# A change to a kernel

A Trainium2 kernel in raw Bass. Each change is traced through the code before it is run; then its result is given, and at the end why.

## The inputs

From the reference program:

~~~python
kernel_name = 'mk_cond_seq_d1_seqx_r2_fb3a59'
~~~

The reference program's inputs, by name, type and shape:

~~~text
x: float32 [4, 1024, 512]
cond_1024: float32 [4, 512]
mask_BxS_bk1: bool [4, 1024]
L0_cond_qkv_w: float32 [1536, 512]
L0_cond_qkv_b: float32 [1536]
L0_cond_proj_w: float32 [512, 512]
L0_cond_proj_b: float32 [512]
L0_cond_fc1_w: float32 [2048, 512]
L0_cond_fc1_b: float32 [2048]
L0_cond_fc2_w: float32 [512, 2048]
L0_cond_fc2_b: float32 [512]
L0_cond_ada_w: float32 [3072, 512]
L0_cond_ada_b: float32 [3072]
~~~

## The kernel

This version passes the check below. Parts that the changes do not touch are left out, as marked.

~~~python
from contextlib import ExitStack
import concourse.bass as bass
from concourse import mybir
F32 = mybir.dt.float32
F32R = mybir.dt.float32r
U8 = mybir.dt.uint8
ALU = mybir.AluOpType
ACT = mybir.ActivationFunctionType
AX_X = mybir.AxisListType.X
B, S, C = 4, 1024, 512
HEADS, HD, HIDDEN = 16, 32, 2048
EPS = 1e-6
P = 128
KT = C // P
TT = S // P
G = C // P
HG = HEADS // G
JT = HIDDEN // G // P
N = 512
HALVES = S // N
# ... lines 21 to 23 left out
MAX_ROW = STACK + 1
# ... lines 25 to 30 left out
Q_PAIR, K_PAIR, V_PAIR = 2, 0, 1
# ... lines 32 to 48 left out
def fillers(n, with_mlp):
    if with_mlp:
        values = [("v", half, k) for half in range(HALVES) for k in range(KT)]
        paired = [("fc2", tt, term) for terms in ((0, 1), (2,)) for tt in range(2) for term in terms]
        slots = list(enumerate(values + paired + [("fc2", tt, term) for tt in range(2, TT) for term in range(3)]))
# ... lines 54 to 60 left out
        for index, (what, half) in enumerate(groups):
# ... lines 62 to 109 left out
def block_kernel(nc, x, cond_t, mask, wqkv, wproj, wfc1, wfc2, proj_b, fc2_b, ada_wt, ada_bt, ada_bg, out):
# ... lines 111 to 113 left out
    with ExitStack() as ctx:
        def sb(name, shape, dt=F32):
            return ctx.enter_context(nc.sbuf_tensor(name, shape, dt))
        def sem(name):
            return ctx.enter_context(nc.semaphore(name))
# ... lines 119 to 122 left out
        mlp_acc = sb("mlp_acc", [P, TT, C])
# ... lines 124 to 159 left out
        ctx.enter_context(nc.sbuf_tensor("h2_region", [P, 2 * KT * S], F32))
# ... lines 161 to 167 left out
        u_hi, u_lo = (u_hi0, u_hi1, u_hi2, u_hi3), (u_lo0, u_lo1, u_lo2, u_lo3)
        ctx.enter_context(nc.sbuf_tensor("big_region", [P, 2 * HG * S], F32))
# ... lines 170 to 173 left out
        ctx.enter_context(nc.sbuf_tensor("w_hi_region", [P, FC1_W], F32))
# ... lines 175 to 179 left out
        ctx.enter_context(nc.sbuf_tensor("w_lo_region", [P, FC1_W + JT], F32))
        (qkv_lo,), (qkv_in,) = in_turn([("qkv_lo", [P, QKV_W], F32R)], [("qkv_in", [P, QKV_W + 3], F32)])
        ctx.enter_context(nc.sbuf_tensor("qkv_region", [P, QKV_W + 3], F32))
        (q_st,), (w2_hi, w2_lo), (_, w2_in) = in_turn(
            [("q_st", [P, HG, S], F32R)],
            [("w2_hi", [P, FC2_W], F32R), ("w2_lo", [P, FC2_W], F32R)],
            [("w2_room", [P, FC2_W], F32R), ("w2_in", [P, FC2_W], F32)],
        )
        ctx.enter_context(nc.sbuf_tensor("q_region", [P, HG * S], F32))
# ... lines 189 to 193 left out
        ctx.enter_context(nc.sbuf_tensor("attn_region", [P, S], F32))
        pair = [ctx.enter_context(nc.psum_tensor(f"pair{i}", [P, S], F32)) for i in range(3)]
        tail = ctx.enter_context(nc.psum_tensor("tail", [P, S], F32))
# ... lines 197 to 219 left out
        even_out = [sem("even1_out"), sem("even2_out")]
# ... lines 221 to 226 left out
        even_split = [sem("h1_even_split"), sem("h2_even_split")]
        odd_split = [sem("h1_odd_split"), sem("h2_odd_split")]
        even_low = [sem("h1_even_low"), sem("h2_even_low")]
        odd_low = [sem("h1_odd_low"), sem("h2_odd_low")]
# ... lines 231 to 274 left out
        proj_full = sem("proj_full")
        proj_added = sem("proj_added")
# ... lines 277 to 283 left out
        u_last_hi = sem("u_last_hi")
        fc2_full = sem("fc2_full")
        fc2_added = sem("fc2_added")
        block = ctx.enter_context(nc.Block())
        def token_tiles(part):
            return slice(0, TT) if part is None else slice(part * TT // 2, (part + 1) * TT // 2)
        def row_block(dram, b):
            return dram[bass.ds(b, 1)].rearrange("o (t p) c -> p (o t) c", p=P)
        ada_late = mlp_acc[:, :, :].rearrange("p (i k) c -> p i k c", i=2)
        def ada(i):
            return ada_late[:, i - 3] if i in (3, 4) else ada_w[:, {0: 0, 1: 1, 2: 2, 5: 3}[i]]
        def stacks(n):
            return (alt_q, alt_k) if isinstance(n, int) and n < G and n % 2 else (q_st, k_st)
        def tail_place(half):
            return tail[:, half * N:(half + 1) * N]
        def norm_place(which, t):
            if which == 1 and t < TT // 2:
                return (tail, pair[Q_PAIR])[t // 2], (t % 2) * N
            return (pair[K_PAIR], pair[V_PAIR])[t % 2], (t // 2 % 2) * N
        def proj_place(tt, at_boundary):
            if at_boundary:
                return (pair[V_PAIR], pair[K_PAIR], tail, pair[V_PAIR])[tt // 2][:, (tt % 2) * N:(tt % 2 + 1) * N]
# ... lines 306 to 313 stand in the diff
        def place(units, what, i):
            return pair[units.index((what, i)) % 3]
        late_row = P // 2
        turns = ((max_cols, max_rows, slice(0, 2 * EARLY_TILES)), (max_cols, max_rows, slice(late_row, late_row + 2 * (TILES - EARLY_TILES))),
                 (den_cols, den_rows, slice(0, 2 * TILES)))
        def at(dram, i):
            return dram[bass.ds(i, 1)].rearrange("o p c -> (o p) c")
        def loops(eng, step):
            for g in range(G - 1):
                step(g, g, None, 0)
            step(G - 1, G - 1, None, 0, ln1=1)
            def batch(b, ln1):
                step(b * G, 0, b * G - G, b, ln2=b - 1)
                with eng.Fori(1, G - 1) as g:
                    step(b * G + g, g, b * G + g - G, b)
                step(b * G + G - 1, G - 1, b * G - 1, b, ln1=ln1, fin=b - 1)
            for b in range(1, B - 1):
                batch(b, b + 1)
            batch(B - 1, None)
        @block.sync
        def _(sp):
# ... lines 335 to 345 left out
            def stack_rows(src, st, part, h, loaded):
                sp.dma_start(st[part * HD:(part + 1) * HD, h, :].bitcast(F32),
                             src[h * HD:(h + 1) * HD, :].bitcast(F32)).then_inc(loaded[h], 16)
# ... lines 349 to 389 left out
            def lone_step(n, ln1):
                if n == 0:
# ... lines 392 to 395 left out
                    sp.wait_ge(even_low[0], TT // 2)
                    sp.wait_ge(odd_low[0], TT // 2)
# ... lines 398 to 423 left out
                if n == G - 1:
                    load_fc1(0, 0)
                    sp.wait_ge(ada_done, 6)
                    sp.dma_start(mlp_acc[:, :, :], fc2_b.broadcast_to((P, TT, C))).then_inc(mlp_acc_loaded, 16)
            def step(n, g, m, b, ln1=None, ln2=None, fin=None):
# ... lines 429 to 433 left out
                if ln2 is not None:
                    sp.wait_ge(proj_added, TT * G * b)
# ... lines 436 to 454 left out
                if ln1 is not None:
                    sp.wait_ge(even_low[0], TT // 2 * (ln1 + 1))
                    sp.wait_ge(odd_low[0], TT // 2 * (ln1 + 1))
# ... lines 458 to 462 left out
                if ln2 is not None and not last_batch:
                    sp.wait_ge(even_low[1], TT // 2 * b)
                    sp.wait_ge(odd_low[1], TT // 2 * b)
                    sp.dma_start(x_next[:, :, :], row_block(x, b + 1)).then_inc(x_loaded, 16)
                if fin is not None:
                    sp.wait_ge(final_ready, b)
                    sp.dma_start(row_block(out, fin), mlp_acc[:, :, :]).then_inc(out_stored, 16)
                    sp.wait_ge(out_stored, 16 * b)
                    sp.dma_start(mlp_acc[:, :, :], fc2_b.broadcast_to((P, TT, C))).then_inc(mlp_acc_loaded, 16)
# ... lines 472 to 484 left out
            for first, end in LAST_STORES:
                sp.wait_ge(final_ready, B - 1 + end)
                sp.dma_start(row_block(out, B - 1)[:, first:end, :], mlp_acc[:, first:end, :]).then_inc(out_stored, 16)
# ... lines 488 to 499 left out
        def _(pool):
# ... lines 501 to 514 left out
            def split_low(part, m, alone=False):
                hi, lo, raw = fc_weights(part, alone)
                for c in range(JT):
                    cols = slice(c * N, (c + 1) * N)
                    pool.wait_ge(w_hi_ready, 2 * JT * m + JT * part + c + 1)
                    nc.gpsimd.tensor_tensor(lo[:, cols], raw[:, cols], hi[:, cols].bitcast(F32), ALU.subtract).then_inc(w_ready, 1)
            def norm_low(which, b, tiles):
                for t in tiles:
                    pool.wait_ge(even_split[which], TT // 2 * b + t // 2 + 1)
                    cols = slice(t * P, (t + 1) * P)
                    nc.gpsimd.tensor_tensor(lows[which][:, :, cols], x_next[:, t, :].rearrange("p (k c) -> p k c", c=P),
                                            highs[which][:, :, cols].bitcast(F32), ALU.subtract).then_inc(even_low[which], 1)
            def qkv_low(chunk):
                cols = slice(chunk * N, (chunk + 1) * N)
                return nc.gpsimd.tensor_tensor(qkv_lo[:, cols], qkv_in[:, cols], qkv_hi[:, cols].bitcast(F32), ALU.subtract)
# ... lines 530 to 552 left out
            def finish(b):
                pool.wait_ge(x1_again, 32 * b)
                pool.wait_ge(fc2_added, TT * G * b)
                for t in range(TT):
                    done = nc.gpsimd.tensor_tensor(mlp_acc[:, t, :], mlp_acc[:, t, :], row2[:, :], ALU.mult)
                done.then_inc(mlp_gated, 1)
                pool.wait_ge(mlp_gated, b)
                for t in range(TT):
                    done = nc.gpsimd.tensor_tensor(mlp_acc[:, t, :], mlp_acc[:, t, :], x_next[:, t, :], ALU.add)
# ... lines 562 to 610 left out
            split_low(1, m, alone=True)
            with pool.Fori(1, G) as g:
                m = g + (B - 1) * G
                split_low(0, m, alone=True)
                split_low(1, m, alone=True)
        def norm_evacuate(eng_is_act, which, b, t):
            for k in range(KT):
                src, o = norm_place(which, t)
                src = src[:, o + k * P:o + (k + 1) * P]
                dst = x_next[:, t, k * P:(k + 1) * P] if eng_is_act else src
                sh = mod[:, 2 * KT * which + k:2 * KT * which + k + 1]
                sc = mod[:, 2 * KT * which + KT + k:2 * KT * which + KT + k + 1]
                if eng_is_act:
                    done = nc.scalar.activation(dst, src, ACT.Identity, bias=sh, scale=sc)
                else:
                    done = nc.vector.tensor_scalar(dst, src, sc, sh, ALU.mult, ALU.add)
            done.then_inc((odd_out if t % 2 else even_out)[which], 1)
        @block.scalar
        def _(act):
# ... lines 630 to 645 left out
                    for t in range(TT)[token_tiles(part)]:
                        nc.scalar.activation(x_next[:, t, :], attn_acc[:, t, :], ACT.Identity, bias=shift[:, t:t + 1],
                                             scale=rstd[:, t:t + 1]).then_inc(norm_ready[1], 1)
                    if part == 0:
                        even_high(1, b, (0, 2))
            def even_high(which, b, tiles):
                for t in tiles:
                    evacuate(which, b, t)
                    act.wait_ge(even_out[which], TT // 2 * b + t // 2 + 1)
                    nc.scalar.activation(highs[which][:, :, t * P:(t + 1) * P],
                                         x_next[:, t, :].rearrange("p (k c) -> p k c", c=P), ACT.Copy).then_inc(even_split[which], 1)
            def gelus(m, alone=False, more=False, n=None, ln1=None, mask_b=None):
                for i in range(JT * HALVES):
                    j, half = i % JT, i // JT
                    act.wait_ge(fc1_full, JT * HALVES * m + i + 1)
                    if i == 1 and not alone:
                        for h in range(HG):
                            act.wait_ge(q_loaded[h], 16 * 3 * (n + 1))
                    if i == 2 and not alone:
                        act.wait_ge(k_lo_ready, n + 1)
# ... lines 666 to 672 stand in the diff
                    nc.scalar.activation(src, src, ACT.Gelu_apprx_tanh, bias=bias).then_inc(u_hi_ready, 1)
                    if ln1 is not None and i in EVEN1_AFTER:
                        even_high(0, ln1, (EVEN1_AFTER[i],))
                    if more and i == V_SPLIT_AFTER:
                        v_weights_high(n + 1)
                    c = i - (1 if alone else JT + 1)
                    if 0 <= c < (JT if alone else 2 if mask_b is None else 0):
                        fc2_high(m, c, alone)
                    if mask_b is not None and i == 0:
                        mask_rows_of_head(mask_b, 0)
            def v_weights_high(n):
                act.wait_ge(wqkv_loaded, 16 * (n + 1))
                nc.scalar.activation(qkv_hi[:, 2 * N:3 * N], qkv_in[:, 2 * N:3 * N], ACT.Copy).then_inc(v_w_hi_ready, 1)
            def fc1_high(m):
                act.wait_ge(raw_loaded, 16 * (m + 1))
                for c in range(JT):
                    cols = slice(c * N, (c + 1) * N)
                    nc.scalar.activation(w_hi[:, cols], w_in[:, cols], ACT.Copy).then_inc(w_hi_ready, 1)
            def mask_rows_of_head(b, h):
                act.wait_ge(mask_loaded, 16 * (b + 1))
# ... lines 693 to 695 left out
            def fc2_high(m, c, alone=False):
                hi, _, raw = fc_weights(1, alone)
                cols = slice(c * N, (c + 1) * N)
                act.wait_ge(chunk_loaded[c], 16 * (m + 1))
                nc.scalar.activation(hi[:, cols], raw[:, cols], ACT.Copy).then_inc(w_hi_ready, 1)
# ... lines 701 to 715 left out
            def lone_start(n, ln1):
# ... lines 717 to 725 left out
                nc.scalar.activation(v_tok[:, :, :].rearrange("p t c -> p (t c)"), pair[V_PAIR][:, :], ACT.Copy).then_inc(v_ready, 1)
# ... lines 727 to 734 left out
            def step(n, g, m, b, ln1=None, ln2=None, fin=None):
# ... lines 736 to 758 left out
                for t in range(TILES):
# ... lines 760 to 763 left out
                    dst = place(units, "score", t)
                    act.wait_ge(neg_max_ready, TILES * n + t + 1)
                    nc.scalar.activation(dst[:, :], dst[:, :], ACT.Exp, bias=neg_max[:, t:t + 1],
# ... lines 767 to 785 left out
            gelus((B - 1) * G, alone=True)
            with act.Fori(1, G) as g:
                m = g + (B - 1) * G
                fc1_high(m)
                gelus(m, alone=True)
        @block.vector
        def _(dve):
# ... lines 793 to 801 left out
            def modulation(which):
                vecs = slice(2 * KT * which, 2 * KT * (which + 1))
                for b in range(B):
                    last = nc.vector.tensor_tensor(mod_all[:, b, vecs],
                                                   tail[:, 0:NMOD * B].rearrange("p (f b) -> p b f", b=B)[:, b, vecs],
                                                   ada_bias[:, vecs], ALU.add)
                last.then_inc(mod_step, 1)
# ... lines 809 to 818 left out
            def pick_mod(which, b, part=None):
                if not known(b, 0):
                    dve.wait_ge(even_out[which], TT // 2 * b)
# ... lines 822 to 825 left out
            def variance1(b):
                dve.wait_ge(x_loaded, 16 * b + 16)
                for t in range(TT):
                    last = nc.vector.bn_stats(bn6[:, t, :], x_next[:, t, :])
                last.then_inc(norm_step, 1)
                dve.wait_ge(norm_step, 3 * b + 1)
                for t in range(TT):
                    last = nc.vector.bn_aggr(mean_var[:, t, :], bn6[:, t, :])
                last.then_inc(var_ready[0], 1)
# ... lines 835 to 844 left out
            def add_and_variance2(n, b, part):
# ... lines 846 to 848 left out
                for i, t in enumerate(ts):
                    add_projection(ts[i + 1:i + 2], n, b, True)
                    dve.wait_ge(proj_added, TT * n + t + 1)
                    last = nc.vector.bn_stats(bn6[:, t, :], attn_acc[:, t, :])
                last.then_inc(norm2_stats, 1)
                dve.wait_ge(norm2_stats, 2 * b + part + 1)
                pick_mod(1, b, part)
                for t in ts:
                    last = nc.vector.bn_aggr(mean_var[:, t, :], bn6[:, t, :])
                last.then_inc(var_ready[1], 1)
            def scale_and_shift2(b, part):
                ts = token_tiles(part)
                index = 2 * b + part
                dve.wait_ge(std_ready[1], index + 1)
                nc.vector.reciprocal(rstd[:, ts], std[:, ts]).then_inc(norm2_rstd, 1)
                dve.wait_ge(norm2_rstd, index + 1)
                nc.vector.scalar_tensor_tensor(out=shift[:, ts], in0=mean_var[:, ts, 0], scalar=-1.0, in1=rstd[:, ts],
                                               op0=ALU.mult, op1=ALU.mult).then_inc(norm2_shift, 1)
            def last_projection_and_norm2(n, b):
                add_and_variance2(n, b, 0)
                add_projection((TT // 2,), n, b, True)
                scale_and_shift2(b, 0)
                add_and_variance2(n, b, 1)
            def odd_high(which, b, tiles):
                def full(t):
                    src, o = norm_place(which, t)
                    return src[:, o:o + N].rearrange("p (k c) -> p k c", c=P)
                for t in tiles:
                    dve.wait_ge(norm_t[which], TT * b + t + 1)
                    norm_evacuate(False, which, b, t)
                for t in tiles:
                    dve.wait_ge(odd_out[which], TT // 2 * b + t // 2 + 1)
                    nc.vector.tensor_copy(highs[which][:, :, t * P:(t + 1) * P], full(t)).then_inc(odd_split[which], 1)
                for t in tiles:
                    cols = slice(t * P, (t + 1) * P)
                    dve.wait_ge(odd_split[which], TT // 2 * b + t // 2 + 1)
                    nc.vector.tensor_tensor(lows[which][:, :, cols], full(t), highs[which][:, :, cols].bitcast(F32),
                                            ALU.subtract).then_inc(odd_low[which], 1)
            def odd_h2(b, tiles):
                dve.wait_ge(mod_ready[1], 2 * b + 2)
                odd_high(1, b, tiles)
            def qk_weights_high(n):
                dve.wait_ge(wqkv_loaded, 16 * n + 16)
                nc.vector.tensor_scalar(qkv_in[:, 0:N], qkv_in[:, 0:N], SCALE, None, ALU.mult)
                nc.vector.tensor_scalar(qkv_in[:, QKV_W:QKV_W + 1], qkv_in[:, QKV_W:QKV_W + 1], SCALE, None, ALU.mult).then_inc(wq_scaled, 1)
                nc.vector.tensor_copy(qkv_hi[:, N:2 * N], qkv_in[:, N:2 * N])
                dve.wait_ge(wq_scaled, n + 1)
                nc.vector.tensor_copy(qkv_hi[:, 0:N], qkv_in[:, 0:N]).then_inc(qk_w_hi_ready, 1)
            def v_weights_high(n):
                nc.vector.tensor_copy(qkv_hi[:, 2 * N:3 * N], qkv_in[:, 2 * N:3 * N]).then_inc(v_w_hi_ready, 1)
            variance1(0)
            normalize1(0)
            qk_weights_high(0)
            v_weights_high(0)
            dve.wait_ge(ada_done, 2)
            modulation(0)
            pick_mod(0, 0)
            dve.wait_ge(mod_ready[0], 1)
            odd_high(0, 0, (1, 3))
            odd_high(0, 0, (5, 7))
# ... lines 909 to 926 stand in the diff
            def add_projection(tiles, n, b, at_boundary=False, beside_scores=False):
                dve.wait_ge(acc_ready, b + 1)
                for tt in tiles:
                    dve.wait_ge(proj_full, TT * n + tt + 1)
# ... lines 931 to 939 stand in the diff
                cols = slice(half * N, (half + 1) * N)
                dve.wait_ge(qkv_full, 2 * HALVES * n + HALVES * i + half + 1)
                nc.vector.scalar_tensor_tensor(out=dst[:, cols], in0=src,
                                               scalar=qkv_in[:, QKV_W + i:QKV_W + i + 1], in1=mask_u8[:, cols],
                                               op0=ALU.add, op1=ALU.mult).then_inc(ready, 1)
            def mask_q_or_k(n, i):
                for half in range(HALVES):
                    mask_half(n, i, half, pair[(Q_PAIR, K_PAIR)[i]][:, half * N:(half + 1) * N])
            def step(n, g, m, b, ln1=None, ln2=None, fin=None):
                if known(n, 0):
                    mask_q_or_k(n, 0)
                    mask_q_or_k(n, 1)
                    dve.wait_ge(v_t, 1)
                    nc.vector.tensor_copy(v_tok[:, :, :].rearrange("p t c -> p (t c)"), pair[V_PAIR][:, :]).then_inc(v_ready, 1)
                    dve.wait_ge(ada_done, 3)
                    gate_row(0)
                    gated_bias_row()
                    dve.wait_ge(ada_done, 4)
                    gate_row(1)
                    qk_weights_high(1)
                    v_weights_high(1)
                elif m is None and ln1 is not None:
                    pick_mod(0, ln1)
                    dve.wait_ge(mod_ready[0], ln1 + 1)
                    odd_high(0, ln1, (1, 3))
                    odd_high(0, ln1, (5, 7))
                if m is not None:
                    if ln2 is not None:
                        dve.wait_ge(mask_loaded, 16 * (b + 1))
                    mask_q_or_k(n, 0)
                    if ln2 is not None:
# ... lines 971 to 976 stand in the diff
                    dve.wait_ge(v_t, n + 1)
                    nc.vector.tensor_copy(v_tok[:, :, :].rearrange("p t c -> p (t c)"), pair[V_PAIR][:, :]).then_inc(v_ready, 1)
                    if not known(g, 0):
                        add_projection(range(TT), n - 1, b)
# ... lines 981 to 988 stand in the diff
                        dve.wait_ge(mod_ready[0], ln1 + 1)
                if m is not None:
                    u_low(m, False, ln1)
                    dve.wait_ge(mlp_acc_loaded, 16 * b)
                more = not (known(b, B - 1) and known(g, G - 1))
                due = fillers(n, m is not None)[1]
                units = query_units() + key_units()
                def max_split(i, first, end):
                    base = turns[i][2].start
                    high, low = slice(base, base + end - first), slice(base + end - first, base + 2 * (end - first))
                    dve.wait_ge(neg_max_ready, TILES * n + end)
                    nc.vector.tensor_copy(max_cols[:, high].bitcast(F32R), neg_max[:, first:end]).then_inc(stat_step, 1)
                    dve.wait_ge(stat_step, 4 * n + i + 1)
                    nc.vector.tensor_tensor(max_cols[:, low], neg_max[:, first:end], max_cols[:, high], ALU.subtract).then_inc(stat_ready, 1)
                def turned_out(i):
                    _, rows, which = turns[i]
                    if i == 0:
                        dve.wait_ge(consts_ready, 2)
                        if not known(n, 0):
                            dve.wait_ge(den_loaded, 16 * n)
# ... lines 1009 to 1013 left out
                def filled(t):
                    for what, i in due.get(t, ()):
                        if what == "fc2":
                            fc2_add(m, i, i % 2)
# ... lines 1018 to 1054 left out
                    qk_weights_high(n + 1)
                if known(n, 0) or ln2 is not None and not known(b, B - 1):
                    variance1(b + 1)
                if known(n, 1):
                    normalize1(1)
                dve.wait_ge(den_bc_ready, n + 1)
                dve.wait_ge(wproj_gated, n + 1)
                if known(g, 0):
                    dve.wait_ge(acc_ready, b + 1)
                if fin is not None:
                    dve.wait_ge(mlp_gated, b)
                for half in range(HALVES):
                    cols = slice(half * N, (half + 1) * N)
                    dve.wait_ge(probs_used, HALVES * TT * n + HALVES * (TT - 1) + half + 1)
                    nc.vector.tensor_tensor(attn_ch[:, cols], tail[:, cols], den_bc[:, cols], ALU.mult).then_inc(attn_ready, 1)
            loops(dve, step)
            last_projection_and_norm2(B * G - 1, B - 1)
            odd_h2(B - 1, (1, 3))
            scale_and_shift2(B - 1, 1)
            odd_h2(B - 1, (5, 7))
            with dve.Fori(0, G - 1) as g:
# ... lines 1076 to 1086 stand in the diff
                nc.vector.tensor_tensor(mlp_acc[:, tt, :], mlp_acc[:, tt, :], attn_acc[:, tt, :], ALU.add).then_inc(final_ready, 1)
        @block.tensor
        def _(pe):
            pe.wait_ge(silu_ready, 1)
            sl = silu[:, :].rearrange("p (k b) -> p k b", b=B)
            def modulate_column(i, f):
                if f == 0:
                    pe.wait_ge(ada_loaded[i], 16)
                col = ((i if i < 2 else i - 1) * KT + f) * B
                for k in range(KT):
                    last = nc.tensor.matmul(tail[:, col:col + B], ada(i)[:, k, f * P:(f + 1) * P], sl[:, k, :],
                                            start=k == 0, stop=k == KT - 1)
                if f == KT - 1:
                    last.then_inc(ada_done, 1)
            def modulate_row(i, k, half):
                if k == 0:
                    pe.wait_ge(ada_loaded[i], 16)
                last = nc.tensor.matmul(tail_place(half)[0:B, :], sl[:, k, :], ada(i)[:, k, :], start=k == 0, stop=k == KT - 1)
                if k == KT - 1:
                    last.then_inc(ada_done, 1)
            def transpose_tile(which, b, t):
                src = x_next
                dst, o = norm_place(which, t)
                pe.wait_ge(norm_ready[which], TT * b + t + 1)
                if which == 0 and t >= 4:
                    out_sem = odd_low if t % 2 else even_out
                    pe.wait_ge(out_sem[which], TT // 2 * b + t // 2 - 1)
# ... lines 1114 to 1124 stand in the diff
                    if a == 2 and h2_lo_at is not None:
                        pe.wait_ge(even_low[1], h2_lo_at)
                        pe.wait_ge(odd_low[1], h2_lo_at)
                    for k in range(KT):
                        last = nc.tensor.matmul(dst, w[:, (j * KT + k) * P:(j * KT + k + 1) * P], h[:, k, half * N:(half + 1) * N],
                                                start=a == 0 and k == 0, stop=a == 2 and k == KT - 1)
                last.then_inc(fc1_full, 1)
            def fc2_piece(m, tt, term):
                if term == 0:
                    if tt >= 2:
                        pe.wait_ge(fc2_added, TT * m + tt - 1)
                    if tt == 0:
                        pe.wait_ge(u_ready, JT * HALVES * m + JT)
                        pe.wait_ge(w_hi_ready, 2 * JT * (m + 1))
                    if tt == TT // 2:
                        pe.wait_ge(u_ready, JT * HALVES * (m + 1))
                if tt == 0 and term == 2:
                    pe.wait_ge(w_ready, 2 * JT * (m + 1))
                fc2_term(tt, term, *((u_lo, w_hi), (u_hi, w_hi), (u_hi, w_lo))[term], tt % 2)
            def three_terms(dst, i, half, k):
                cols = slice((i * KT + k) * P, (i * KT + k + 1) * P)
                w_low = qkv_lo[:, cols]
                for a, (w, h) in enumerate(((w_low, h1_hi), (qkv_hi[:, cols], h1_hi), (qkv_hi[:, cols], h1_lo))):
                    last = nc.tensor.matmul(dst, w, h[:, k, half * N:(half + 1) * N],
                                            start=k == 0 and a == 0, stop=k == KT - 1 and a == 2)
                return last
            def v_piece(n, half, k, place):
                if k == 0:
                    pe.wait_ge(v_w_ready, n + 1)
                last = three_terms(tail_place(place), 2, half, k)
                if k == KT - 1:
                    last.then_inc(v_full, 1)
            def query_or_key_piece(i, half, k, dst):
# ... lines 1158 to 1166 stand in the diff
            def fc2_alone(m):
                pe.wait_ge(fc2_added, TT * m)
                pe.wait_ge(w_ready, 2 * JT * (m + 1))
                pe.wait_ge(u_ready, JT * HALVES * m + JT)
                for tt in range(TT):
                    if tt >= 2:
# ... lines 1173 to 1181 stand in the diff
                    full = tail_place(tail_half(n + 1, "proj", tt)) if beside_scores else proj_place(tt, at_boundary)
                    nc.tensor.matmul(full, attn_ch[:, tt * P:(tt + 1) * P],
                                     w_proj[:, :], start=True, stop=True).then_inc(proj_full, 1)
            def query_or_key(place, half):
                for k in range(KT):
                    query_or_key_piece((Q_PAIR, K_PAIR).index(place), half, k, pair[place][:, half * N:(half + 1) * N])
            def last_projection(n):
                pe.wait_ge(wproj_gated, n + 1)
                for tt in range(TT):
                    if tt >= 6:
                        pe.wait_ge(proj_added, TT * n + tt - 5)
                    project(n, (tt,), at_boundary=True)
            for i in range(2):
                for f in range(KT):
                    modulate_column(i, f)
            pe.wait_ge(consts_ready, 2)
            for t in range(TT):
                transpose_tile(0, 0, t)
            pe.wait_ge(qk_w_ready, 1)
            pe.wait_ge(even_low[0], TT // 4)
            pe.wait_ge(odd_low[0], TT // 4)
            def step(n, g, m, b, ln1=None, ln2=None, fin=None):
                if known(n, 0):
                    query_or_key(Q_PAIR, 0)
                    pe.wait_ge(even_low[0], TT // 2)
                    pe.wait_ge(odd_low[0], TT // 2)
                if m is not None or known(n, 0):
                    query_or_key(Q_PAIR, 1)
                if ln2 is not None:
                    last_projection(n - 1)
                    pe.wait_ge(proj_added, TT * (n - 1) + 4)
                if m is not None or known(n, 0):
                    query_or_key(K_PAIR, 0)
                    if ln2 is None:
                        query_or_key(K_PAIR, 1)
# ... lines 1217 to 1221 left out
                if ln2 is not None:
                    pe.wait_ge(proj_added, TT * n)
                for t in range(TT):
                    last = nc.tensor.transpose(pair[V_PAIR][:, t * P:(t + 1) * P], v_ch[:, t * P:(t + 1) * P], ident[:, :])
                last.then_inc(v_t, 1)
# ... lines 1227 to 1230 left out
                if m is not None and not known(g, 0):
                    pe.wait_ge(q_full_ready, HALVES * (n + 1))
                    pe.wait_ge(wproj_gated, n)
                    for tt in range(TT):
                        if tt == 2:
                            pe.wait_ge(v_ready, n + 1)
                        if tt >= 4:
                            pe.wait_ge(proj_added, TT * n - TT + tt - 3)
                        project(n - 1, (tt,))
                if ln2 is not None:
# ... lines 1241 to 1243 left out
                    query_or_key(K_PAIR, 1)
                    pe.wait_ge(k_full_ready, HALVES * (n + 1))
                    pe.wait_ge(v_ready, n + 1)
                    for odd in range(2):
                        pe.wait_ge((even_split, odd_split)[odd][1], TT // 2 * ln2 + TT // 4)
                if m is not None:
                    pe.wait_ge(attn_ready, HALVES * n)
                    pe.wait_ge(proj_added, TT * n - 2)
                    for i in range(JT * HALVES):
                        if ln2 is not None and i == JT:
                            pe.wait_ge(even_low[1], TT // 2 * b)
                            pe.wait_ge(odd_low[1], TT // 2 * b)
                        fc1(m, i, h2_lo_at=TT // 2 * ln2 + TT // 4 if ln2 is not None and i == 0 else None)
# ... lines 1257 to 1259 left out
                        if ln1 is not None:
                            if i == 0:
                                pe.wait_ge(k_full_ready, HALVES * (n + 1))
                                pe.wait_ge(proj_added, TT * n)
# ... lines 1264 to 1269 left out
                for which, ln in ((0, ln1), (1, ln2)):
                    if ln is not None:
                        pe.wait_ge(even_out[which], TT // 2 * ln + TT // 2)
# ... lines 1273 to 1281 left out
                if m is not None and not known(g, 0):
                    pe.wait_ge(proj_added, TT * n)
# ... lines 1284 to 1289 left out
                def weigh(kt, half):
                    if half == 0:
                        if kt == 0:
                            if m is not None:
                                pe.wait_ge(fc2_added, TT * (m + 1))
                            elif n > 0:
                                pe.wait_ge(proj_added, TT * n)
                            pe.wait_ge(v_ch_ready, HALVES * (n + 2) if more else HALVES * (n + 1))
                        pe.wait_ge(exp_done, 2 * TILES * n + TILES + keys_through(kt))
                    for h in range(HG):
                        last = nc.tensor.matmul(tail[h * HD:(h + 1) * HD, half * N:(half + 1) * N],
# ... lines 1301 to 1303 left out
                    last.then_inc(probs_used, 1)
                def free_half(what, i):
# ... lines 1306 to 1310 left out
                    if earlier == "proj":
                        pe.wait_ge(proj_added, TT * (n - 1) + j + 1)
# ... lines 1313 to 1316 left out
                def fill(t):
                    for what, i, part in at.get(t, ()):
# ... lines 1319 to 1333 left out
                        elif more:
                            if m is not None and part == 0:
                                pe.wait_ge(u_ready, JT * HALVES * (m + 1) - 1 + i)
                            if ln1 is not None and part == 0:
                                pe.wait_ge(even_low[0], TT // 2 * ln1 + TT // 4 * (i + 1))
                                pe.wait_ge(odd_low[0], TT // 2 * ln1 + TT // 4 * (i + 1))
                            v_piece(n + 1, i, part, half)
                for p, (what, i) in enumerate(units):
# ... lines 1342 to 1351 left out
                    if p == Q_PAIR and m is not None:
                        pe.wait_ge(u_ready, JT * HALVES * m + JT + 2)
                    if p == V_PAIR:
                        for which, ln in ((0, ln1), (1, ln2)):
                            if ln is not None:
                                pe.wait_ge(odd_low[which], TT // 2 * ln + TT // 2)
                    if p == V_PAIR and m is None:
                        pe.wait_ge(v_ready, n + 1)
                    dst = pair[p % 3]
                    if what == "score":
# ... lines 1362 to 1365 left out
                        for half in range(HALVES):
                            last = nc.tensor.matmul(dst[:, half * N:(half + 1) * N], stacks(n)[0][0:MAX_ROW, h, qt * P:(qt + 1) * P],
                                                    stacks(n)[1][0:MAX_ROW, h, half * N:(half + 1) * N], start=True, stop=True)
                        last.then_inc(score_full, 1)
                        fill(i)
                    elif what == "turn":
                        pe.wait_ge(stat_ready, 3 * n + i + 1)
                        nc.tensor.transpose(dst[:, 0:P], turns[i][0][:, :], ident[:, :]).then_inc(stat_turned, 1)
                    elif what == "key":
                        kt, h = KEY_ORDER[i]
                        if i == 0:
                            pe.wait_ge(rows_loaded[0], 16 * (n + 1))
                        if kt == 0 and h == EARLY:
                            pe.wait_ge(rows_loaded[1], 16 * (n + 1))
                        for half in range(HALVES):
                            last = nc.tensor.matmul(dst[:, half * N:(half + 1) * N], stacks(n)[1][0:MAX_ROW + 2, h, kt * P:(kt + 1) * P],
                                                    stacks(n)[0][0:MAX_ROW + 2, h, half * N:(half + 1) * N], start=True, stop=True)
                        last.then_inc(score_t_full, 1)
                        if weighed_after(i) is not None:
                            weigh(*weighed_after(i))
                    else:
                        pe.wait_ge(den_loaded, 16 * (n + 1))
                        for half in range(HALVES):
                            last = nc.tensor.matmul(dst[:, half * N:(half + 1) * N], head_sel[:, :], den_row[:, half * N:(half + 1) * N],
                                                    start=True, stop=True)
                        last.then_inc(den_spread, 1)
                if more and (m is not None or n == G - 1):
                    pe.wait_ge(qk_w_ready, n + 2)
                    pe.wait_ge(exp_done, 2 * TILES * n + TILES + Q_EARLY_AFTER)
                    query_or_key(Q_PAIR, 0)
                for half in range(HALVES):
# ... lines 1397 to 1421 stand in the diff
    import numpy as np
    import concourse.bacc as bacc
    from concourse.bass_utils import run_bass_kernel_spmd
    def rows(a):
        return np.ascontiguousarray(a)
    def wrapped(a):
        return np.concatenate([a, a[:1]], axis=0)
    qkv = np.asarray(L0_cond_qkv_w).reshape(3, G, P, KT, P).transpose(1, 4, 0, 3, 2).reshape(G, P, QKV_W)
    qkv_b = np.asarray(L0_cond_qkv_b).reshape(3, G, P).transpose(1, 2, 0)
    fc1 = np.asarray(L0_cond_fc1_w).reshape(G, JT, P, KT, P).transpose(0, 4, 1, 3, 2).reshape(G, P, FC1_W)
    fc1_b = np.asarray(L0_cond_fc1_b).reshape(G, JT, P).transpose(0, 2, 1)
    fc2 = np.asarray(L0_cond_fc2_w).reshape(C, G, JT, P).transpose(1, 3, 2, 0).reshape(G, P, FC2_W)
    ada = np.asarray(L0_cond_ada_w).reshape(6, C, KT, P).transpose(0, 3, 2, 1)
    ada_b = np.asarray(L0_cond_ada_b).reshape(6, KT, P)
    arrays = {
        "x": rows(x),
        "cond_t": rows(np.asarray(cond_1024).reshape(B, KT, P).transpose(2, 1, 0).reshape(P, KT * B)),
        "mask": rows(mask_BxS_bk1),
        "wqkv": rows(wrapped(np.concatenate([qkv, qkv_b], axis=2))),
        "wproj": rows(np.asarray(L0_cond_proj_w).T.reshape(G, P, C)),
        "wfc1": rows(wrapped(np.concatenate([fc1, fc1_b], axis=2))),
# ... lines 1443 to 1455 left out
~~~

## The check

Each version is built for the chip and then run in the instruction-level simulator with its race detector on. The run must end, and the outputs must be finite and agree with the reference within bounds. A version can fail by a data race, a semaphore race, a deadlock, NaN or inf, wrong values, a read of memory that it has not written, or a refusal by the build. The simulator fills memory that was never written with NaN and refuses most reads of bytes that still belong to an earlier tile.

## Change 1, to the kernel above

~~~diff
--- before.py
+++ after.py
@@ -306,8 +306,8 @@
             return pair[(Q_PAIR, V_PAIR)[tt // 2 % 2]][:, (tt % 2) * N:(tt % 2 + 1) * N]
         def fc_weights(part, alone):
             return (w2_hi, w2_lo, w2_in) if part and alone else (w_hi, w_lo, w_in)
-        def fc1_place(i, alone):
-            of = (pair[Q_PAIR], pair[K_PAIR] if alone else tail)[i % 4 // 2]
+        def fc1_place(i):
+            of = (pair[Q_PAIR], tail)[i % 4 // 2]
             return of[:, (i % 2) * N:(i % 2 + 1) * N]
         highs, lows = (h1_hi, h2_hi), (h1_lo, h2_lo)
         spare_row = k_st[:, 0, 0:C].bitcast(F32)
@@ -666,7 +666,7 @@
                     if i == 3 and not alone:
                         for h in range(HG):
                             act.wait_ge(k_loaded[h], 16 * 3 * (n + 1))
-                    src = fc1_place(i, alone)
+                    src = fc1_place(i)
                     bias = w_in[:, FC1_W + j:FC1_W + j + 1]
                     if alone or i < JT * HALVES - 1:
                         nc.scalar.activation(u_hi[j][:, half * N:(half + 1) * N], src, ACT.Gelu_apprx_tanh, bias=bias)
@@ -909,18 +909,18 @@
             def u_last_high(m):
                 i = JT * HALVES - 1
                 dve.wait_ge(u_hi_ready, JT * HALVES * (m + 1))
-                nc.vector.tensor_copy(u_hi[JT - 1][:, N:2 * N], fc1_place(i, False)).then_inc(u_last_hi, 1)
+                nc.vector.tensor_copy(u_hi[JT - 1][:, N:2 * N], fc1_place(i)).then_inc(u_last_hi, 1)
             def u_last_low(m):
                 i = JT * HALVES - 1
                 dve.wait_ge(u_last_hi, m + 1)
-                nc.vector.tensor_tensor(u_lo[JT - 1][:, N:2 * N], fc1_place(i, False), u_hi[JT - 1][:, N:2 * N].bitcast(F32),
+                nc.vector.tensor_tensor(u_lo[JT - 1][:, N:2 * N], fc1_place(i), u_hi[JT - 1][:, N:2 * N].bitcast(F32),
                                         ALU.subtract).then_inc(u_ready, 1)
             def u_low(m, alone=False, ln1=None):
                 for i in range(JT * HALVES if alone else JT * HALVES - 1):
                     j, half = i % JT, i // JT
                     cols = slice(half * N, (half + 1) * N)
                     dve.wait_ge(u_hi_ready, JT * HALVES * m + i + 1)
-                    nc.vector.tensor_tensor(u_lo[j][:, cols], fc1_place(i, alone), u_hi[j][:, cols].bitcast(F32),
+                    nc.vector.tensor_tensor(u_lo[j][:, cols], fc1_place(i), u_hi[j][:, cols].bitcast(F32),
                                             ALU.subtract).then_inc(u_ready, 1)
                     if ln1 is not None and i in ODD1_AFTER:
                         odd_high(0, ln1, (ODD1_AFTER[i],))
@@ -931,9 +931,9 @@
                     full = tail_place(tail_half(n + 1, "proj", tt)) if beside_scores else proj_place(tt, at_boundary)
                     nc.vector.tensor_tensor(attn_acc[:, tt, :], full,
                                             attn_acc[:, tt, :], ALU.add).then_inc(proj_added, 1)
-            def fc2_add(m, tt, half):
+            def fc2_add(m, tt, half, alone=False):
                 dve.wait_ge(fc2_full, TT * m + tt + 1)
-                nc.vector.tensor_tensor(mlp_acc[:, tt, :], tail[:, half * N:(half + 1) * N], mlp_acc[:, tt, :],
+                nc.vector.tensor_tensor(mlp_acc[:, tt, :], (pair[K_PAIR] if alone else tail)[:, half * N:(half + 1) * N], mlp_acc[:, tt, :],
                                         ALU.add).then_inc(fc2_added, 1)
             def mask_half(n, i, half, src):
                 dst, ready = ((qf, q_full_ready), (kf, k_full_ready))[i]
@@ -971,6 +971,9 @@
                         last_projection_and_norm2(n - 1, ln2)
                     if ln1 is not None:
                         pick_mod(0, ln1)
+                    if ln2 is not None:
+                        odd_h2(ln2, (1, 3))
+                        scale_and_shift2(ln2, 1)
                     mask_half(n, 1, 0, pair[K_PAIR][:, 0:N])
                     if ln2 is None:
                         mask_half(n, 1, 1, pair[K_PAIR][:, N:2 * N])
@@ -981,8 +984,6 @@
                     if ln1 is not None:
                         normalize1(ln1)
                     if ln2 is not None:
-                        odd_h2(ln2, (1, 3))
-                        scale_and_shift2(ln2, 1)
                         mask_half(n, 1, 1, pair[K_PAIR][:, N:2 * N])
                         odd_h2(ln2, (5, 7))
                     if ln1 is not None:
@@ -1076,11 +1077,11 @@
                 m = g + (B - 1) * G
                 u_low(m, alone=True)
                 for tt in range(TT):
-                    fc2_add(m, tt, tt % 2)
+                    fc2_add(m, tt, tt % 2, True)
             u_low(B * G - 1, alone=True)
             dve.wait_ge(x1_again, 32 * (B - 1) + 16)
             for tt in range(TT):
-                fc2_add(B * G - 1, tt, tt % 2)
+                fc2_add(B * G - 1, tt, tt % 2, True)
                 dve.wait_ge(fc2_added, TT * (B * G - 1) + tt + 1)
                 nc.vector.tensor_tensor(mlp_acc[:, tt, :], mlp_acc[:, tt, :], spare_row, ALU.mult).then_inc(mlp_gated, 1)
                 dve.wait_ge(mlp_gated, B + tt)
@@ -1114,11 +1115,11 @@
                 for k in range(KT):
                     last = nc.tensor.transpose(dst[:, o + k * P:o + (k + 1) * P], src[:, t, k * P:(k + 1) * P], ident[:, :])
                 last.then_inc(norm_t[which], 1)
-            def fc1(m, i, alone=False, h2_lo_at=None):
+            def fc1(m, i, h2_lo_at=None):
                 j, half = i % JT, i // JT
                 if i >= 4:
                     pe.wait_ge(u_ready, JT * HALVES * m + i - 3)
-                dst = fc1_place(i, alone)
+                dst = fc1_place(i)
                 if i < JT:
                     pe.wait_ge(w_ready, 2 * JT * m + j + 1)
                 for a, (w, h) in enumerate(((w_lo, h2_hi), (w_hi, h2_hi), (w_hi, h2_lo))):
@@ -1158,9 +1159,9 @@
                 last = three_terms(dst, i, half, k)
                 if k == KT - 1:
                     last.then_inc(qkv_full, 1)
-            def fc2_term(tt, term, u, w, half):
+            def fc2_term(tt, term, u, w, half, alone=False):
                 for j in range(JT):
-                    last = nc.tensor.matmul(tail[:, half * N:(half + 1) * N], u[j][:, tt * P:(tt + 1) * P],
+                    last = nc.tensor.matmul((pair[K_PAIR] if alone else tail)[:, half * N:(half + 1) * N], u[j][:, tt * P:(tt + 1) * P],
                                             w[:, j * C:(j + 1) * C], start=term == 0 and j == 0, stop=term == 2 and j == JT - 1)
                 if term == 2:
                     last.then_inc(fc2_full, 1)
@@ -1173,9 +1174,9 @@
                         pe.wait_ge(fc2_added, TT * m + tt - 1)
                     if tt == TT // 2:
                         pe.wait_ge(u_ready, JT * HALVES * (m + 1))
-                    fc2_term(tt, 0, u_hi, w2_hi, tt % 2)
-                    fc2_term(tt, 1, u_hi, w2_lo, tt % 2)
-                    fc2_term(tt, 2, u_lo, w2_hi, tt % 2)
+                    fc2_term(tt, 0, u_hi, w2_hi, tt % 2, True)
+                    fc2_term(tt, 1, u_hi, w2_lo, tt % 2, True)
+                    fc2_term(tt, 2, u_lo, w2_hi, tt % 2, True)
             def project(n, tiles, at_boundary=False, beside_scores=False):
                 for tt in tiles:
                     pe.wait_ge(attn_ready, HALVES * n + tt // (TT // HALVES) + 1)
@@ -1397,25 +1398,26 @@
                     weigh(TT - 1, half)
             loops(pe, step)
             last_projection(B * G - 1)
-            pe.wait_ge(proj_added, TT * G * B)
-            for t in range(TT):
+            m = (B - 1) * G
+            pe.wait_ge(proj_added, TT * G * B - 2)
+            for t in range(TT // 2):
                 transpose_tile(1, B - 1, t)
-            def fc1_alone(m, tiles):
-                for i in tiles:
-                    fc1(m, i, alone=True)
-            m = (B - 1) * G
-            pe.wait_ge(even_low[1], TT // 2 * (B - 1) + TT // 4)
-            pe.wait_ge(odd_low[1], TT // 2 * (B - 1) + TT // 4)
-            fc1_alone(m, range(JT // 2))
-            pe.wait_ge(even_out[1], TT // 2 * B)
-            fc1_alone(m, range(JT // 2, JT))
-            pe.wait_ge(even_low[1], TT // 2 * B)
-            pe.wait_ge(odd_low[1], TT // 2 * B)
-            fc1_alone(m, range(JT, JT * HALVES))
+            for split in (even_split, odd_split):
+                pe.wait_ge(split[1], TT // 2 * (B - 1) + TT // 4)
+            for i in range(JT * HALVES):
+                if i == JT:
+                    pe.wait_ge(even_low[1], TT // 2 * B)
+                    pe.wait_ge(odd_low[1], TT // 2 * B)
+                fc1(m, i, h2_lo_at=TT // 2 * (B - 1) + TT // 4 if i == 0 else None)
+                if i < 2:
+                    pe.wait_ge(proj_added, TT * G * B)
+                    for t in range(2 * i + 4, 2 * i + 6):
+                        transpose_tile(1, B - 1, t)
             fc2_alone(m)
             with pe.Fori(1, G) as g:
                 m = g + (B - 1) * G
-                fc1_alone(m, range(JT * HALVES))
+                for i in range(JT * HALVES):
+                    fc1(m, i)
                 fc2_alone(m)
 def kernel(x, cond_1024, mask_BxS_bk1, L0_cond_qkv_w, L0_cond_qkv_b, L0_cond_proj_w, L0_cond_proj_b,
            L0_cond_fc1_w, L0_cond_fc1_b, L0_cond_fc2_w, L0_cond_fc2_b, L0_cond_ada_w, L0_cond_ada_b):
~~~

### Trace

1. The hunks, in order.
 - `fc1_place` loses `alone`; fc1 always lands in `pair[Q_PAIR]` (i%4 = 0,1) or `tail` (2,3). The callers `gelus`, `u_last_high`, `u_last_low`, `u_low` and `fc1` follow.
 - `fc2_add` and `fc2_term` gain `alone`, which selects `pair[K_PAIR]`. `fc2_alone` and the final DVE loops pass True.
 - In the DVE `step`, `odd_h2(ln2, (1, 3))` and `scale_and_shift2(ln2, 1)` move before `mask_half(n, 1, 0, ...)` and the `v_tok` copy.
 - The PE tail has `proj_added` at TT*G*B-2, transposes 0..3, a wait on splits, fc1 0 and 1 each followed by two transposes, then the rest. `fc1_alone` is gone.

2. Constants: TT=8, G=4, B=4, KT=4, JT=4, HALVES=2, N=512 fp32, so each half of a pair is one 2 KiB bank. The last projection has n=15 and the lone MLP starts at m=12.

3. Do the two sides of fc1 agree on place? Writer `dst = fc1_place(i)`, ACT `src = fc1_place(i)` and DVE `u_low` use the same function. i=0 is Q[0:512], 1 is Q[512:], 2 is tail[0:512], 3 is tail[512:], 4..7 repeat. fc2 goes to K half tt%2 in both `fc2_term(..., True)` and `fc2_add(..., True)`. In-step `fc2_piece` and `filled` keep the default and stay on tail on both sides. The names match.

4. First transposes. `last_projection(15)` puts tt 0,1 in V, 2,3 in K, 4,5 in tail, 6,7 in V. `pe.wait_ge(proj_added, 126)` means tiles 0..5 are added (15*8+6=126), so tail is read out. `norm_place(1, t)` gives t=0 tail[0:], 1 tail[512:], 2 Q[0:], 3 Q[512:]. Is Q free? The last projection never uses Q. Project tile 5 waited for `attn_ready` 32, which DVE issues after `den_bc_ready` 16 and the last `probs_used`, and `weigh` itself waited on `exp_done`. V, still holding tt 6,7, is not touched by transposes 0..3.

5. Can the DVE reach 126 without PE? `add_and_variance2(15, 3, 0)` adds 0..3, then tile 4 is added, then `scale_and_shift2(3, 0)` waits for ACT's std, then tiles 5..7. PE's tt=6 waits for 121 and tt=7 for 122, both met by tiles 0 and 1. No cycle.

6. fc1(12, 0) writes Q[0:512], where tile 2 stood. Tile 2 is even: ACT moves it to `x_next`, waits for `even_out` and increments `even_split`. `pe.wait_ge(split[1], 14)` covers tiles 0 and 2. The a=0 and a=1 terms read h2_hi columns 0:512, which are tiles 0..3, covered by both splits at 14.

7. Does fc1(12, 1) overwrite tile 3 while the DVE still subtracts from it? `odd_high` reads `full(t)` for `lows` after `odd_split`, so the split alone would be too weak. However fc1(12, 0) at a==2 executes `pe.wait_ge(odd_low[1], 14)`, and PE issues i=1 after that wait. That also frees tail[512:] (tile 1) for i=3; tail[0:512] (tile 0) was free at the even split.

8. Transposes 4..7 come after `pe.wait_ge(proj_added, 128)`: tile 4 to K[0:], 5 to V[0:], 6 to K[512:], 7 to V[512:]. All projection reads of K and V are done at 128. fc1 0..3 touch only Q and tail, so no bank is shared. Tiles 4..7 of h2_hi and h2_lo are columns 512:1024, while fc1 0..3 read columns 0:512.

9. At i=4, `even_low[1]` and `odd_low[1]` are waited to 16, so half 1 of h2 is complete and K and V hold nothing live. i=4 rewrites Q[0:512] after `u_ready` 97, the DVE read of the gelu left there. i=5 needs 98, i=6 99, i=7 100; each frees exactly its place.

10. Could the new PE order deadlock? Transposes 4 and 5 now follow fc1(12, 0), which waits for `w_ready` >= 97. That needs `split_low(0, 12)` on Pool and `fc1_high(12)` on ACT. If either stood behind tiles 4 or 6 of norm 2, the cycle would be real. The ACT and Pool lines between `loops` and the printed closing calls are left out. The same shape is suggested in `step`, where `fc1(m, 0, h2_lo_at=...)` for ln2 also begins at splits of half the tiles. The printed lines show no cycle; this remains the open risk. The DVE's own waits for the odd tiles name neither weights nor gelus before `u_low`.

11. `fc2_alone(12)` first waits for `fc2_added` 96, `w_ready` 104 and `u_ready` 100, then writes K[0:512]. Tile 4 left it by `even_low` 16. tt=2 waits for `fc2_added` 97, tt=7 for 102: the previous user of each half. At tt=4, `u_ready` 104 is waited.

12. Loop wrap, m=13: fc1(13, 0..3) has no `u_ready` wait of its own, yet writes Q and tail. The wait for 104 in `fc2_alone(12)` ordered every DVE read of both. fc2 of m=12 may still be read by the DVE from K; fc1 no longer writes K, so this is looser than before. `fc2_alone(13)` waits for `fc2_added` 104 before K. m=15 is the same, and the final DVE loop reads K after `fc2_full`.

13. The moved DVE block, b=1 (n=4, ln2=0). `odd_h2(0, (1, 3))` waits for `mod_ready[1]` 2, which both `pick_mod` parts have supplied the work for, and for `norm_t[1]` 2 and 4. Does PE need `k_full_ready` 9 or `v_ready` 5 before those transposes? PE does Q half 1, last projection, K half 0, waits for `proj_added` 32, does the V transposes and `v_t`, then enters `if ln2 is not None:`, whose first three lines are left out and must hold transposes 0..3, since the later waits on splits need them. The printed waits `k_full_ready` and `v_ready` stand after `query_or_key(K_PAIR, 1)`, behind that gap. All adds are complete in `last_projection_and_norm2`, before the block, so 32 is reached.

14. `scale_and_shift2(0, 1)` waits for `std_ready[1]` 2, fed by `var_ready[1]` already issued. ACT's part 1 may sit behind `even_high(1, b, (0, 2))`, which needs tiles 0 and 2 from PE, and these do not depend on K or V masks in printed lines. Does delaying K half 0 and V expose them? PE writes K[0:512] and V next for transposes 4 and 5, after `k_full_ready` 10 and `v_ready` 5. Those waits still hold both back. Norm tiles 1 and 3 occupy tail and Q, and Q was read by `mask_q_or_k(n, 0)` earlier on the DVE.

15. Same-engine reads in the moved block keep their own waits: `odd_out`, `odd_split`, `norm2_rstd`. The last chained value, `shift`, is consumed by ACT through `norm2_shift`. No engine or memory operand kind changes: PE writes PSUM, DVE has one PSUM input in each add. The Trainium skill's PSUM page warns that same bank and quadrant collide even at disjoint columns; the 512-column halves are separate banks, so the steps above respect it.

16. Weighing: values, places and counts agree. The riskiest new access is fc1(12, 1) over tile 3, closed by `pe.wait_ge(odd_low[1], h2_lo_at)` inside fc1(12, 0). The leftover doubt is a cycle through unseen ACT or Pool order at the end (step 10) or in the ln2 step (step 13). The forecast is a pass, with deadlock as the alternative.

Verdict before the run: it passes the check (chance of passing: 77 in 100).

### Result

The version passed the check.

## Why change 1 passed

A near version failed with a data race:

~~~text
PsumBankConflict: PSUM bank conflict (core 0): PE WRITE(tail) and the earlier DVE READ(tail) both use PSUM bank 7, partitions 0-31, and nothing orders them: the earlier instruction is DVE instruction #1567 and engine PE is only synchronized with DVE instructions through #1566.
Prior Instruction I-7920 : DVE TensorTensor wait:S[proj_full]>=126 out=[dt.float32@attn_acc_set+2560:[[4096, 128], [1, 512]]] in=[dt.float32@tail_set+512:[[1024, 128], [1, 512]], dt.float32@attn_acc_set+2560:[[4096, 128], [1, 512]]] op=AluOpType.add  update:S[proj_added]++1
[cut]
~~~

From that version to this one:

~~~diff
--- before.py
+++ after.py
@@ -972,4 +972,7 @@
                     if ln1 is not None:
                         pick_mod(0, ln1)
+                    if ln2 is not None:
+                        odd_h2(ln2, (1, 3))
+                        scale_and_shift2(ln2, 1)
                     mask_half(n, 1, 0, pair[K_PAIR][:, 0:N])
                     if ln2 is None:
@@ -982,6 +985,4 @@
                         normalize1(ln1)
                     if ln2 is not None:
-                        odd_h2(ln2, (1, 3))
-                        scale_and_shift2(ln2, 1)
                         mask_half(n, 1, 1, pair[K_PAIR][:, N:2 * N])
                         odd_h2(ln2, (5, 7))
@@ -1399,4 +1400,5 @@
             last_projection(B * G - 1)
             m = (B - 1) * G
+            pe.wait_ge(proj_added, TT * G * B - 2)
             for t in range(TT // 2):
                 transpose_tile(1, B - 1, t)
~~~

The easiest place to break is the first transposes after `last_projection(B * G - 1)`. `proj_place` keeps projection tiles 4 and 5 in `tail`, and `norm_place(1, t)` puts transposes 0 and 1 into those same two banks. `pe.wait_ge(proj_added, TT * G * B - 2)` waits for 126 = 15*8+6, so the DVE has finished adding tiles 0 to 5.

The near version lacks that wait. Its message names the pair: a PE write of `tail`, and the DVE add with `wait:S[proj_full]>=126` that reads `tail_set+512`, which is tile 5 in bank 7. PE's last projection tiles wait only for 121 and 122. `transpose_tile` waits for `norm_ready`, which ACT raises after `scale_and_shift2(b, 0)`. The DVE issues that after the add of tile 4 but before the add of tile 5, so the chain likely gives the "through #1566" of the message, one short of #1567.

The rule is in the message, and the Trainium skill's PSUM page agrees: two engines on one bank and quadrant need an order. Later reuse is closed too: `odd_low` at 14 inside `fc1(m, 0, ...)` frees tile 3's bank, the waits at 16 free K, and `fc2_alone` waits for `u_ready` 104 before the next m.

On a chip. No chip run of this version is shown, and a pass in the simulator leaves that open.

The trace in hindsight. The forecast was right. Step 4 decided it: "`pe.wait_ge(proj_added, 126)` means tiles 0..5 are added", the very wait whose absence made the near version fail. One remark is false: step 12 says that fc1 no longer writing K makes the overlap with the fc2 reads "looser than before". Before the change the lone fc1 used Q and K while fc2 used `tail`, so the two were already disjoint; the change only swaps K and `tail`, and the verdict does not depend on the remark. Step 16 ranked tile 3's bank as the riskiest access, although the near run broke at tile 5's bank, which step 4 had already closed. Steps 10 and 13 rested on left-out ACT, Pool and PE lines; step 13 inferred that transposes 0..3 stand in them. The pass settles both doubts about a cycle in the simulator only: neither the closing fc1 order nor the moved DVE block deadlocks there.

To carry over. When transposes or matmuls are moved into a PSUM bank that a projection used, check that a wait covers the last reader of each half: a chain through another engine may end one DVE instruction too early.
